# A change to a kernel

A Trainium2 kernel in raw Bass. Each change is traced through the code before it is run; then its result is given, and at the end why.

## The inputs

The reference program's inputs, by name, type and shape:

~~~text
L0_attn_x: float32 [8, 256, 128]
L0_attn_Wq: float32 [1024, 128]
L0_attn_Wk: float32 [1024, 128]
L0_attn_Wv: float32 [2048, 128]
L0_attn_Wb: float32 [16, 128]
L0_attn_Wa: float32 [16, 128]
L0_attn_A_log: float32 [16]
L0_attn_dt_bias: float32 [16]
L0_attn_Wo: float32 [128, 2048]
L0_attn_conv_q: float32 [1024, 4]
L0_attn_conv_k: float32 [1024, 4]
L0_attn_conv_v: float32 [2048, 4]
L0_ffn_weight: float32 [128, 128]
L1_attn_wq: float32 [128, 128]
L1_attn_wk: float32 [32, 128]
L1_attn_wv: float32 [32, 128]
L1_attn_wo: float32 [128, 128]
L1_ffn_Wr: float32 [8, 128]
L1_ffn_Wg: float32 [8, 512, 128]
L1_ffn_Wu: float32 [8, 512, 128]
L1_ffn_Wd: float32 [8, 128, 512]
~~~

## The kernel

This version passes the check below. Parts that the changes do not touch are left out, as marked.

~~~python
import concourse.bass as bass
from concourse import mybir
from contextlib import ExitStack
F32 = mybir.dt.float32
BF16 = mybir.dt.bfloat16
ALU = mybir.AluOpType
ACT = mybir.ActivationFunctionType
AX = mybir.AxisListType
NB, T, D = 8, 256, 128
H, DK, DV = 16, 64, 128
NE, DFF = 8, 512
NP = NB // 2
NT = 16
GH = 2
NG = H // GH
NJ = GH * 4
# ... lines 17 to 27 stand in the diff
        def sem(name):
            return ctx.enter_context(nc.semaphore(name))
        bank = [ctx.enter_context(nc.psum_tensor(f"bank{i}", [128, 512], F32)) for i in range(8)]
        X = sb("X", [128, NT, 128])
        ident = sb("ident", [128, 128])
        identb = sb("identb", [128, 128], BF16)
        emask = sb("emask", [128, 256])
        emaskb = sb("emaskb", [128, 2, 128], BF16)
        lmask = sb("lmask", [128, 2, 64])
        sel = sb("sel", [128, 30])
        wab = sb("wab", [128, 96])
        cst = sb("cst", [128, 1])
        nh = sb("nh", [128, 8])
        conv = sb("conv", [128, 32, 4])
        acst = sb("acst", [128, 5])
        WQ = sb("WQ", [128, 6144])
        wqkv = WQ[:, 0:4096]
        wo = WQ[:, 4096:6144].rearrange("p (h d) -> p h d", h=H)
        SM = sb("SM", [128, 6405])
        gB, gE = SM[96:112, 3072:3584], SM[96:112, 3584:4096]
        gx, gl, gc, gn, reset = (SM[0:80, o:o + 512] for o in (3072, 3584, 4096, 4608, 5120))
        TT = SM[:, 5888:6400].rearrange("p (t m) -> p t m", t=16)
        CS = SM[:, 5632:5888].rearrange("p (q k h) -> p q k h", q=NP, k=4)
        gate = SM[0:80, 6400:6405]
# ... lines 52 to 63 left out
        bmask = sb("bmask", [128, 64])
        idle = sb("idle", [128, 512], BF16)
        ones = sb("ones", [128, 32])
# ... lines 67 to 77 left out
        xT = sb("xnT", [128, 3, 512])
        xn = sb("xn", [128, 4, 128])
# ... lines 80 to 87 stand in the diff
        awk = W2[:, 1024:1280].rearrange("p (x c) -> p x c", x=2)
        awv, wr = W2[:, 1280:1312], W2[:, 1312:1320]
        tri = W2[:, 1320:1448].rearrange("p (t a b) -> p t a b", t=2, a=8)
# ... lines 91 to 99 stand in the diff
        QT = [SM[:, o:o + 1024].bitcast(BF16).rearrange("p (x m t) -> p x m t", x=2, m=4) for o in (2048, 3072)]
# ... lines 101 to 109 left out
        RG = [et[:, 0, :], et[:, 1, :], qb[:, 0, :], qb[:, 1, :]]
        CMP = flat(XP[:, :, :])[:, 0:256].rearrange("p (t a b) -> p t a b", t=4, a=8)
        CM2 = flat(XP[:, :, :])[:, 256:512].rearrange("p (t a b) -> p t a b", t=4, a=8)
# ... lines 113 to 122 stand in the diff
        s_nst, s_nag, s_nvar, s_nrs, s_nxn, s_ntr, s_nxT = (
            sem(f"s_n{n}") for n in ("st", "ag", "var", "rs", "xn", "tr", "xT"))
        s_kproj, s_kcopy, s_ktap, s_kconv, s_ktanh, s_kfin, s_ksq, s_ksel = (
            sem(f"s_k{n}") for n in ("proj", "copy", "tap", "conv", "tanh", "fin", "sq", "sel"))
        s_vproj, s_vcopy, s_vtap, s_vconv, s_vtanh, s_vfin, s_vtr, s_vV = (
            sem(f"s_v{n}") for n in ("proj", "copy", "tap", "conv", "tanh", "fin", "tr", "V"))
        s_gab, s_gd, s_ga, s_gn, s_gl, s_gs = (sem(f"s_g{n}") for n in ("ab", "d", "a", "n", "l", "s"))
        s_cst, s_cs, s_mk, s_gk, s_exp, s_am = (sem(f"s_{n}") for n in ("cst", "cs", "mk", "gk", "exp", "am"))
        s_bi, s_su, s_tt, s_i0, s_iy, s_ix, s_ia, s_ip, s_ib, s_ic, s_in, s_id, s_yfd, s_yfo, s_yfc = (
            sem(f"s_{n}") for n in ("bi", "su", "tt", "i0", "iy", "ix", "ia", "ip", "ib", "ic", "in", "id", "yfd", "yfo", "yfc"))
        s_bo = [sem(f"s_bo{a}") for a in range(4)]
        s_u1p, s_u1, s_v2p, s_v2, s_u2p, s_u2 = (sem(f"s_{n}") for n in ("u1p", "u1", "v2p", "v2", "u2p", "u2"))
        s_o, s_osq, s_ot, s_ms, s_mt, s_r1, s_r2, s_wo, s_x = (
            sem(f"s_{n}") for n in ("o", "osq", "ot", "ms", "mt", "r1", "r2", "wo", "x"))
        s_sgn, s_sgp, s_sgx = sem("s_sgn"), sem("s_sgp"), sem("s_sgx")
        s_one = sem("s_one")
        (s_ak, s_akv, s_akb, s_aq, s_a1, s_ay, s_a2, s_ad, s_bm, s_bx, s_tp, s_cm, s_ct, s_cq, s_de, s_dx, s_sm, s_dv, s_dc,
# ... lines 140 to 146 stand in the diff
        def squares_of(t):
# ... lines 148 to 171 left out
        NORMS = [(a, p, 4 * p, 4, xT[:, p % 3, :]) for a, p in
# ... lines 173 to 178 left out
        NI = {(a, i): k for k, (a, i, _, _, _) in enumerate(NORMS)}
# ... lines 180 to 198 left out
        STEPS += [("turn", k) for k in range(4)] + [("exp", a) for a in range(6)] + [("sum", 0), ("exp", 6), ("pv", 0)]
        STEPS += [("exp", a) for a in range(7, 12)] + [("sum", 1), ("pv", 1), ("fin", 0)]
        DSTEPS = [(0, g, 0) for g in range(4)] + [(1, g, t) for g in range(4) for t in range(2)]
# ... lines 202 to 212 stand in the diff
            q, i = (it - SH * ch) // NA, (it - SH * ch) % NA
            return (q,) + STEPS[i] if 0 <= q < NP and i < len(STEPS) else (0, "none", 0)
        USE5 = []
# ... lines 216 to 223 stand in the diff
                    USE5.append((kind, 2 * q + ch, k))
            if it in NORM_AT:
                USE5.append(NORM_AT[it])
# ... lines 227 to 230 left out
        def read5(use):
# ... lines 232 to 243 stand in the diff
        @block.sync
        def _(e):
            e.dma_start(X[:, :, :], x_d.rearrange("b (c p) d -> p (b c) d", p=128)).then_inc(l_x, 16)
            e.dma_start(ident[:, :], ident_d).then_inc(l_id, 16)
            e.dma_start(conv[:, :, :], conv_d).then_inc(l_cv, 16)
            e.dma_start(wqkv, wqkv_d).then_inc(l_wq, 16)
# ... lines 250 to 262 stand in the diff
                    e.dma_start(ahead[p, :, :, k, :], gn[32 * k + 32:32 * k + 48, :].rearrange("h (b t) -> h b t", b=2)).then_inc(s_row, 16)
                e.wait_ge(s_row, 32 * p + 32)
            def spread(n, i):
# ... lines 266 to 268 left out
                if i < 4:
                    e.dma_start(EX[:, i, :], ahead[p, h:h + 1, i // 2, :, :].rearrange("o k t -> o (k t)").to_broadcast([128, 512])).then_inc(s_ring[i // 4], 16)
                else:
                    e.dma_start(EX[:, i, :].rearrange("p (x t) -> p x t", x=4),
                                ahead[p, h:h + 1, :, :, 128:256].rearrange("o b k t -> o (b k) t").to_broadcast([128, 4, 128])).then_inc(s_ring[i // 4], 16)
# ... lines 274 to 285 left out
            def weights():
                e.wait_ge(s_gk, 3 * (NN - 2))
                for dst, src in ((flat(awq), awq_d), (flat(awk), awk_d), (awv, awv_d), (wr, wr_d), (flat(tri), tri_d), (amask, amask_d),
                                 (flat(awo), awo_d)):
                    e.dma_start(dst, src).then_inc(l_aw, 16)
# ... lines 291 to 296 stand in the diff
                    for i in range(6):
                        spread(n + 1, i)
# ... lines 299 to 313 stand in the diff
            def norm(key, b, free, value):
                i = NI[key]
                _, _, _, w, _ = NORMS[i]
                e.wait_ge(s_nxn, i + 1)
                if i != 1:
                    e.wait_ge(free, value)
                if i:
                    e.wait_ge(s_nxT, i)
                for k in range(w):
                    ins = e.transpose(b[:, k * 128:(k + 1) * 128], xn[:, k, :], ident[:, :])
                ins.then_inc(s_ntr, 1)
            def gap_wait(s):
# ... lines 326 to 328 left out
                key = gap(s, "norm")
# ... lines 330 to 568 left out
            def att(ch, it):
                q, kind, k = step(it, ch)
# ... lines 571 to 667 left out
            def router(p):
                x = xT[:, (p + 1) % 2, :]
                e.wait_ge(s_nxT, NI["ex", p] + 1)
                e.wait_ge(*free5(("router", p)))
# ... lines 672 to 724 stand in the diff
                first, n = MORE[s] if s in MORE else (0, 0)
# ... lines 726 to 791 left out
        def _(e):
            def norm(key):
                i = NI[key]
                _, _, _, w, home = NORMS[i]
                e.wait_ge(s_ntr, i + 1)
                b = bank[0] if i != 1 and i <= NI["at", 0] else bank[5]
                return e.activation(home[:, 0:w * 128], b[:, 0:w * 128], ACT.Copy).then_inc(s_nxT, 1)
# ... lines 799 to 903 left out
            for t in range(NK0):
# ... lines 905 to 915 left out
                if t == 13:
                    norm(("l0", 1))
                if t == NK0 - 2:
                    lengths1(0)
# ... lines 920 to 926 stand in the diff
            exp(0, 0)
            exp(0, 1)
            def split1(q, ch, i):
# ... lines 930 to 936 left out
                e.activation(ab[ch][f % 2].bitcast(BF16)[:, 0:512], kb[ch] if i == 0 else bankP(q, ch)[:, :], ACT.Copy).then_inc(s_a1[ch], 1)
# ... lines 938 to 941 left out
            def att(ch, it):
                q, kind, k = step(it, ch)
# ... lines 944 to 950 left out
                elif kind == "exp":
# ... lines 952 to 954 left out
                        e.wait_ge(s_dv[ch], 2 * q + 1)
# ... lines 956 to 976 stand in the diff
                    norm(NORM_AT[it])
# ... lines 978 to 1033 left out
        def _(e):
            def norm(key, part=0):
                i = NI[key]
                _, _, t0, w, _ = NORMS[i]
                if part == 2:
                    pass
                elif key[0] == "sg":
                    e.wait_ge(s_x, 8 * NG * (key[1] + 1))
                elif key[0] == "at":
                    e.wait_ge(s_sgx, key[1] + 1)
                s = st[:, i % 2, :]
                st6, mv, rs = (s[:, o:o + k * 4].rearrange("p (k w) -> p k w", k=4) for o, k in ((0, 6), (24, 2), (32, 2)))
                if part < 2:
                    for k in range(w):
                        ins = e.bn_stats(st6[:, k, :], X[:, t0 + k, :])
                    ins.then_inc(s_nst, 1)
                if part == 1:
                    return
                e.wait_ge(s_nst, i + 1)
                for k in range(w):
                    ins = e.bn_aggr(mv[:, k, :], st6[:, k, :])
                ins.then_inc(s_nag, 1)
                e.wait_ge(s_nag, i + 1)
                e.tensor_scalar(rs[:, 0:w, 0], mv[:, 0:w, 1], 1e-5, None, ALU.add).then_inc(s_nvar, 1)
            def norm2(key):
                i = NI[key]
                _, _, t0, w, _ = NORMS[i]
                s = st[:, i % 2, :]
                mv, rs = (s[:, o:o + k * 4].rearrange("p (k w) -> p k w", k=4) for o, k in ((24, 2), (32, 2)))
# ... lines 1063 to 1068 stand in the diff
            def k2(t):
# ... lines 1070 to 1072 left out
            def tap(c, y, ct, s_c, v, k):
                if k:
                    e.wait_ge(s_c, 3 * v + k)
                e.scalar_tensor_tensor(c, y[:, :, k:k + 256], conv[:, ct, k:k + 1], c, ALU.mult, ALU.add).then_inc(s_c, 1)
# ... lines 1077 to 1128 left out
            def am(n, i):
                q = 6 * n + i
                part, hh = i // 2, i % 2
# ... lines 1132 to 1212 left out
            for t in range(NK0):
# ... lines 1214 to 1218 left out
                if t == 3:
                    e.wait_ge(s_gexp, 1)
                    e.tensor_scalar(gate[:, 4:5], gate[:, 3:4], gate[:, 2:3], None, ALU.mult).then_inc(s_set, 1)
# ... lines 1222 to 1226 left out
                if t == 10:
                    e.wait_ge(s_set, NS_SET)
                    e.wait_ge(l_rs, 16)
                    for k in range(5):
                        gates2(0, k)
# ... lines 1232 to 1239 stand in the diff
                src = kb[ch] if i == 0 else bankP(q, ch)[:, :]
                e.wait_ge(s_a1[ch], f + 1)
                e.scalar_tensor_tensor(yb[ch][f % 2], ab[ch][f % 2].bitcast(BF16)[:, 0:512], acst[:, c:c + 1], src,
                                       ALU.mult, ALU.add).then_inc(s_ay[ch], 1)
# ... lines 1244 to 1267 left out
            def att(ch, it):
                q, kind, k = step(it, ch)
# ... lines 1270 to 1299 left out
                elif kind == "sum":
                    e.wait_ge(s_sm[ch], 2 * q + k + 1)
                    e.reciprocal(RC[ch], b5[:, :]).then_inc(s_b5, 1)
                elif kind == "pv":
# ... lines 1304 to 1307 left out
                    e.tensor_tensor(CT[ch][:, k, :], b[:, :], RC[ch], ALU.mult).then_inc(s_dc[ch], 1)
                elif kind == "fin":
                    e.wait_ge(s_eo[ch], q + 1)
# ... lines 1311 to 1317 stand in the diff
                e.tensor_copy(LG[:, :, :], bank[5][:, 0:32].rearrange("p (t e) -> p t e", t=4)).then_inc(s_rd, 1)
                e.wait_ge(s_rd, a + 1)
                e.tensor_reduce(S1[:, :], LG[:, :, :], AX.X, ALU.max).then_inc(s_rd, 1)
# ... lines 1321 to 1328 stand in the diff
                e.reciprocal(S1[:, :], S1[:, :]).then_inc(s_rd, 1)
                e.wait_ge(s_rd, a + 5)
                e.tensor_tensor(SC[:, :, :], SC[:, :, :], S1[:, :].unsqueeze(2).to_broadcast([128, 4, 8]), ALU.mult).then_inc(s_rd, 1)
                e.wait_ge(s_rd, a + 6)
                other = SC[:, :, :].unsqueeze(2).to_broadcast([128, 4, 8, 8])
                own = SC[:, :, :].unsqueeze(3).to_broadcast([128, 4, 8, 8])
                e.tensor_tensor(CMP, other, own, ALU.is_ge)
                e.tensor_tensor(CM2, other, own, ALU.is_gt).then_inc(s_rd, 1)
                e.wait_ge(s_rd, a + 7)
                for t in range(4):
                    e.tensor_tensor(CMP[:, t], CMP[:, t], tri[:, 0], ALU.mult)
                    ins = e.tensor_tensor(CM2[:, t], CM2[:, t], tri[:, 1], ALU.mult)
                ins.then_inc(s_rd, 1)
                e.wait_ge(s_rd, a + 8)
                e.tensor_tensor(CMP, CMP, CM2, ALU.add).then_inc(s_rd, 1)
# ... lines 1344 to 1375 stand in the diff
                    for ch in range(2):
                        e.wait_ge(*read5(("fin", 2 * p + ch, 0)))
                    norm(("ex", p))
                if it + 1 in NORM_EX:
                    norm2(NORM_EX[it + 1])
                if it + 5 in NORM_AT:
                    norm(NORM_AT[it + 5])
# ... lines 1383 to 1403 stand in the diff
                has_k, has_g, has_i, has_j, has_w = LAG < s < NN, 0 <= g < NN, 0 <= i < NN, 0 <= j < NN, w >= 0
# ... lines 1405 to 1464 left out
        def _(e):
            def norm(key):
                i = NI[key]
                _, _, _, w, _ = NORMS[i]
                rs = st[:, i % 2, 32:40].rearrange("p (k w) -> p k w", k=4)
                e.wait_ge(s_nvar, i + 1)
                if i:
                    e.wait_ge(s_nrs, i)
                e.tensor_tensor(rs[:, 0:w, 0], rs[:, 0:w, 0], nh[:, 0:w], ALU.pow).then_inc(s_nrs, 1)
# ... lines 1474 to 1480 stand in the diff
            def substitute(n):
# ... lines 1482 to 1495 left out
            def masks(n):
                em = emask[:, :].rearrange("p (k t) -> p k t", k=2)
# ... lines 1498 to 1507 left out
            for s in range(LAG, NN + LAG + 3):
# ... lines 1509 to 1519 left out
                    e.memset(SM[:, 4608:5120], 0.0).then_inc(s_one, 1)
# ... lines 1521 to 1528 stand in the diff
    from concourse import mybir as _mybir
    from concourse.bass_utils import run_bass_kernel_spmd as _run
    i = {k: np.asarray(v) for k, v in inputs.items()}
    c = np.ascontiguousarray
    f4 = np.float32
    r = np.arange(128)
    arrays = {
# ... lines 1536 to 1538 left out
        "wo": i["L0_attn_Wo"].T.reshape(16, 128, 128).transpose(1, 0, 2),
        "sgn": i["L0_ffn_weight"].T,
        "awq": i["L1_attn_wq"].T.reshape(128, 2, 2, 4, 8).transpose(0, 1, 3, 2, 4).reshape(128, 128),
# ... lines 1542 to 1550 stand in the diff
    for lv in range(6):
# ... lines 1552 to 1555 left out
    sel = (np.arange(30)[None, :] - 14 == s // 64).astype(f4)
    wab = np.zeros((128, 96), f4)
    gate = np.zeros((80, 3), f4)
# ... lines 1559 to 1562 left out
    reset = np.ones((80, 512), f4)
    reset[:, ::256] = 0
    e = np.arange(8)
    tri = np.stack([e[None, :] < e[:, None], e[None, :] > e[:, None]]).astype(f4)
    part = np.array([[0, 0, 1, 0, 2, 1], [0, 1, 0, 2, 0, 1]])
    acst = np.zeros((128, 5), f4)
# ... lines 1569 to 1573 left out
    acst[[48, 49, 50, 112, 113, 114], 4] = 1
    arrays |= {
# ... lines 1576 to 1578 left out
        "emask": np.concatenate([np.where(t <= s, f4(-1e30), f4(0)), np.where(t < s, f4(-1e30), f4(0))], axis=1),
        "lmask": lm,
        "sel": sel,
# ... lines 1582 to 1587 stand in the diff
        w = np.zeros((128, arrays[k].shape[1] // 8, 64), f4)
        w[:, :, :48] = np.tile(arrays[k].reshape(128, -1, 8), (1, 1, 6))
        arrays[k] = w.reshape(128, -1)
    w = np.zeros((4, 32, 4, 128), f4)
    w[:, :8] = i["L1_attn_wo"].T.reshape(4, 4, 8, 128).transpose(0, 2, 1, 3)
# ... lines 1593 to 1600 stand in the diff
    args = [nc.dram_tensor(k, v.shape, _mybir.dt.from_np(v.dtype), kind="ExternalInput").ap() for k, v in arrays.items()]
    out = nc.dram_tensor("out_0_dram", (NB, T, D), _mybir.dt.float32, kind="ExternalOutput").ap()
# ... lines 1603 to 1605 left out
~~~

## The check

Each version is built for the chip and then run in the instruction-level simulator with its race detector on. The run must end, and the outputs must be finite and agree with the reference within bounds. A version can fail by a data race, a semaphore race, a deadlock, NaN or inf, wrong values, a read of memory that it has not written, or a refusal by the build. The simulator fills memory that was never written with NaN and refuses most reads of bytes that still belong to an earlier tile.

## Change 1, to the kernel above

~~~diff
--- before.py
+++ after.py
@@ -17,11 +17,13 @@
 NN = NP * NG
 RK = 10
 LAG = 9
+NTL = (4 * 128 * 2 + 127 * NE) // 128
+NWT = 4
 def flat(a):
     names = "abcde"[:len(a.shape) - 1]
     return a.rearrange("p " + " ".join(names) + " -> p (" + " ".join(names) + ")")
 def program(nc, x_d, wqkv_d, conv_d, wab_d, gate_d, wo_d, sgn_d, awq_d, awk_d, awv_d, awo_d,
-            wr_d, wg_d, wu_d, wd_d, acst_d, ident_d, bmask_d, emask_d, lmask_d, sel_d, reset_d, tri_d, amask_d, out_d):
+            wr_d, wall_d, acst_d, ident_d, bmask_d, emask_d, lmask_d, sel_d, reset_d, tri_d, amask_d, disp_d, out_d):
     with ExitStack() as ctx:
         def sb(name, shape, dt=F32):
             return ctx.enter_context(nc.sbuf_tensor(name, shape, dt))
@@ -80,8 +82,9 @@
         st = sb("st", [128, 2, 40])
         RR = sb("RR", [128, 2, 4, GH])
         KQf = flat(KQ[:, :, :, :, :])
-        wg = KQf[:, 0:4096].rearrange("p (e f) -> p e f", e=NE)
-        wu = KQf[:, 4096:8192].rearrange("p (e f) -> p e f", e=NE)
+        WT = [KQf[:, 1536 * i:1536 * i + 1536] for i in range(NWT)]
+        disp = KQf[:, 6144:6421]
+        ahead_of, all_ones, kvs, pidx, kv128 = disp[:, 0:128], disp[:, 128:256], disp[:, 256:272], disp[:, 272:273], disp[:, 273:277]
         W2 = KQf[:, 8192:10240]
         sgn = sb("sgn", [128, 128])
         awq = W2[:, 0:1024].rearrange("p (x c) -> p x c", x=8)
@@ -91,9 +94,27 @@
         amask = W2[:, 1448:1512]
         amaskT = amask.bitcast(BF16)
         awo = W2[:, 1512:2024].rearrange("p (m n) -> p m n", m=4)
-        wd = WQ[:, 0:4096].rearrange("p (e f d) -> p e f d", e=NE, f=4)
+        XS = WQ[:, 0:128 * NTL].rearrange("p (k d) -> p k d", d=128)
+        XE = WQ[:, 2048:2048 + 128 * NTL]
+        YG = WQ[:, 4096:5120].rearrange("p (a t d) -> p a t d", a=2, t=4)
+        R01 = WQ[:, 5120:5184].rearrange("p (a t e) -> p a t e", a=2, t=4)
+        M01 = WQ[:, 5184:5248].rearrange("p (a t e) -> p a t e", a=2, t=4)
+        SEL = WQ[:, 5248:5280].rearrange("p (t e) -> p t e", t=4)
+        SL = WQ[:, 5280:5312].rearrange("p (t e) -> p t e", t=4)
+        TL, ST8, EN = (WQ[:, o:o + 8] for o in (5312, 5320, 5328))
+        SF = WQ[:, 5336:5344].rearrange("p (a t) -> p a t", a=2)
+        EK = WQ[:, 5344:5344 + NTL]
+        T84 = WQ[:, 5360:5392].rearrange("p (e k) -> p e k", e=8)
+        T88 = WQ[:, 5392:5456].rearrange("p (a b) -> p a b", a=8)
+        TK8 = WQ[:, 5456:5456 + 8 * NTL].rearrange("p (k e) -> p k e", e=8)
+        WAB = WQ[:, 5584:5600].rearrange("p (q a t) -> p q a t", q=2, a=2)
+        SLOT = WQ[:, 5600:5616].bitcast(mybir.dt.int32).rearrange("p (q a t) -> p q a t", q=2, a=2)
+        ROW = WQ[:, 5616:5648].bitcast(mybir.dt.int32).rearrange("p (q k) -> p q k", q=2)
+        xs = nc.dram_tensor("xs", (128 * NTL, 128), F32, kind="Internal").ap()
+        ys = nc.dram_tensor("ys", (128 * NTL, 128), F32, kind="Internal").ap()
         AMf = flat(AMt[:, :, :, :, :])
-        HB = [AMf[:, 4096 + i * 512:4608 + i * 512] for i in range(8)]
+        HB = [AMf[:, 4096 + i * 512:4608 + i * 512] for i in range(4)]
+        YS = AMf[:, 6144:6144 + 128 * NTL].rearrange("p (k d) -> p k d", d=128)
         Vf, YFf, kyf, vyf = flat(Vt[:, :, :, :, :]), flat(YF[:, :, :]), flat(ky[:, :, :, :]), flat(vy[:, :, :, :])
         PT = [[AMf[:, i * 512:(i + 1) * 512] for i in range(8)], [Vf[:, i * 512:(i + 1) * 512] for i in range(8)]]
         MXP = [SM[:, o:o + 1024].bitcast(BF16).rearrange("p (c x m n) -> p c x m n", c=2, x=2, m=4) for o in (0, 1024)]
@@ -113,10 +134,10 @@
         LG = sb("LG", [128, 4, 8])
         SC = sb("SC", [128, 4, 8])
         S1 = sb("S1", [128, 4])
-        CB = sb("CB", [128, 2, 4, 8])
-        (l_x, l_id, l_wq, l_cv, l_wab, l_gate, l_sel, l_em, l_idp, l_lm, l_rs, l_wo, l_ac, l_sgn) = (
-            sem(f"l_{n}") for n in ("x", "id", "wq", "cv", "wab", "gate", "sel", "em", "idp", "lm", "rs", "wo", "ac", "sgn"))
-        l_aw, l_gu, l_wd = sem("l_aw"), [sem(f"l_gu{i}") for i in range(8)], sem("l_wd")
+        CB = sb("CB", [128, 4, 8])
+        (l_x, l_id, l_wq, l_cv, l_wab, l_gate, l_sel, l_msk, l_rs, l_wo, l_as) = (
+            sem(f"l_{n}") for n in ("x", "id", "wq", "cv", "wab", "gate", "sel", "msk", "rs", "wo", "as"))
+        l_aw, l_dp = sem("l_aw"), sem("l_dp")
         s_row, s_ring = sem("s_row"), [sem("s_ring0"), sem("s_ring1")]
         s_out = sem("s_out")
         s_set, s_zero, s_gexp = sem("s_set"), sem("s_zero"), sem("s_gexp")
@@ -140,7 +161,9 @@
          s_eo) = ([sem(f"s_{n}0"), sem(f"s_{n}1")] for n in (
              "ak", "akv", "akb", "aq", "a1", "ay", "a2", "ad", "bm", "bx", "tp", "cm", "ct", "cq", "de", "dx", "sm", "dv", "dc", "eo"))
         s_b5 = sem("s_b5")
-        s_rp, s_rd, s_re, s_cb = (sem(f"s_{n}") for n in ("rp", "rd", "re", "cb"))
+        s_rp, s_rd, s_re, s_ps = (sem(f"s_{n}") for n in ("rp", "rd", "re", "ps"))
+        s_z, s_sc, s_xl, s_xp, s_xc, s_yc, s_yd, s_yg = (sem(f"s_{n}") for n in ("z", "sc", "xl", "xp", "xc", "yc", "yd", "yg"))
+        s_wt = [sem(f"s_wt{i}") for i in range(NWT)]
         s_g, s_u, s_rg, s_h, s_dn, s_xe = (sem(f"s_{n}") for n in ("g", "u", "rg", "h", "dn", "xe"))
         def ct_of(t):
             return (1 - t % 2) * 8 + (t // 2) % 8
@@ -202,11 +225,14 @@
         SH, NA = 8, 40
         ITEMS = {}
         for p in range(NP):
-            for k in range(36):
-                ITEMS[NA * (p + 1) + 13 + (10 * k // 9 if p < NP - 1 else k)] = (p, k)
-        NIT = max(ITEMS) + 1
+            for k in range(2 * NTL + 1):
+                ITEMS[NA * (p + 1) + 23 + k] = (p, k)
+        NORM_EX = {NA * (p + 1) + 10: ("ex", p) for p in range(NP)}
+        R1, R2, R3, R4, R5, R6 = 1, 3, 6, 7, 12, 48
+        NIT = NA * NP + 10 + R6 + 1
+        def behind(it, k):
+            return NORM_EX[it - k][1] if it - k in NORM_EX else None
         NORM_AT = {NA * q + 33: ("at", q + 1) for q in range(NP - 1)}
-        NORM_EX = {NA * (p + 1) + 10: ("ex", p) for p in range(NP)}
         MORE = {NN + LAG: (0, 8), NN + LAG + 1: (8, 10), NN + LAG + 2: (18, 8)}
         DRAIN = 26
         def step(it, ch):
@@ -216,8 +242,10 @@
         for it in range(NIT):
             if it in NORM_EX:
                 USE5.append(NORM_EX[it])
-            if it - 1 in NORM_EX:
-                USE5.append(("router", NORM_EX[it - 1][1]))
+            if behind(it, R1) is not None:
+                USE5.append(("router", behind(it, R1)))
+            if behind(it, R3) is not None:
+                USE5.append(("places", behind(it, R3)))
             for ch in range(2):
                 q, kind, k = step(it, ch)
                 if kind in ("kv", "sum", "fin"):
@@ -232,12 +260,15 @@
             if use[0] in ("at", "ex"):
                 return s_nxT, NI[use] + 1
             if use[0] == "router":
-                return s_rd, 11 * use[1] + 1
+                return s_rd, ND * use[1] + 1
+            if use[0] == "places":
+                return s_rd, ND * use[1] + 24
             return s_b5, len([u for u in USE5[:USE5.index(use) + 1] if u[0] in ("kv", "sum", "fin")])
         def free5(use):
             i = USE5.index(use)
             return read5(USE5[i - 1]) if i else (s_am, 6 * NN)
         NS_SET = 9
+        ND = 32
         NSU = 29
         NK0 = 2 * LAG + 2
         block = ctx.enter_context(nc.Block())
@@ -250,13 +281,13 @@
             e.dma_start(wab[:, :], wab_d).then_inc(l_wab, 16)
             e.dma_start(gate[:, 0:3], gate_d).then_inc(l_gate, 16)
             e.dma_start(sel[:, :], sel_d).then_inc(l_sel, 16)
-            e.dma_start(emask[:, :], emask_d).then_inc(l_em, 16)
-            e.dma_start(bmask[:, :], bmask_d).then_inc(l_idp, 16)
-            e.dma_start(lmask[:, :, :], lmask_d[:, 4:6, :]).then_inc(l_lm, 16)
+            e.dma_start(emask[:, :], emask_d).then_inc(l_msk, 16)
+            e.dma_start(bmask[:, :], bmask_d).then_inc(l_msk, 16)
+            e.dma_start(lmask[:, :, :], lmask_d[:, 4:6, :]).then_inc(l_msk, 16)
             e.dma_start(reset, reset_d).then_inc(l_rs, 16)
             e.dma_start(wo, wo_d).then_inc(l_wo, 16)
-            e.dma_start(acst[:, :], acst_d).then_inc(l_ac, 16)
-            e.dma_start(sgn[:, :], sgn_d).then_inc(l_sgn, 16)
+            e.dma_start(acst[:, :], acst_d).then_inc(l_as, 16)
+            e.dma_start(sgn[:, :], sgn_d).then_inc(l_as, 16)
             def lengths(p):
                 e.wait_ge(s_gs, p + 1)
                 for k in range(2):
@@ -291,6 +322,11 @@
             lengths(0)
             for i in range(6):
                 spread(0, i)
+            e.wait_ge(s_set, NS_SET - 1)
+            for k in range(0, NTL, 2):
+                m = min(2, NTL - k)
+                e.dma_start(xs.rearrange("(p r) d -> p r d", p=128)[:, k:k + m, :],
+                            idle[:, 0:256 * m].bitcast(F32).rearrange("p (r d) -> p r d", d=128)).then_inc(s_z, 16)
             for n in range(NN):
                 if n + 1 < NN:
                     if (n + 1) % NG == 0: lengths((n + 1) // NG)
@@ -299,15 +335,30 @@
                 blocks(n)
                 if n == NN - 3: weights()
             e.wait_ge(s_gk, 3 * NN)
-            for i in range(4):
-                e.dma_start(wg[:, 2 * i:2 * i + 2, :], wg_d[:, 2 * i:2 * i + 2, :]).then_inc(l_gu[2 * i], 16)
-                e.dma_start(wu[:, 2 * i:2 * i + 2, :], wu_d[:, 2 * i:2 * i + 2, :]).then_inc(l_gu[2 * i + 1], 16)
-            e.wait_ge(s_vproj, 2 * NN)
-            e.dma_start(wd, wd_d).then_inc(l_wd, 16)
-            for t in range(NT):
-                p, k = t // 4, t % 4
-                e.wait_ge(s_xe, 4 * (NE * p + NE - 1) + k + 1)
-                e.dma_start(out_d[t // 2, (t % 2) * 128:(t % 2) * 128 + 128, :], X[:, t, :]).then_inc(s_out, 16)
+            e.dma_start(disp, disp_d).then_inc(l_dp, 16)
+            def rows_in(p):
+                e.wait_ge(s_sc, 128 * p + 128)
+                e.wait_ge(s_xp, 4 * p)
+                for b in range(4):
+                    w = min(4, NTL - 4 * b)
+                    e.dma_start(XS[:, 4 * b:4 * b + w, :],
+                                xs[512 * b:512 * b + 128 * w, :].rearrange("(k s) d -> s k d", s=128)).then_inc(s_xl, 16)
+            def result(p, k):
+                e.wait_ge(s_yc, NTL * p + k + 1)
+                if k == 0:
+                    e.wait_ge(s_yg, 128 * p)
+                e.dma_start(ys[128 * k:128 * k + 128, :], YS[:, k, :]).then_inc(s_yd, 16)
+            def put(p):
+                for k in range(4):
+                    t = 4 * p + k
+                    e.wait_ge(s_xe, 8 * p + 4 + k + 1)
+                    e.dma_start(out_d[t // 2, (t % 2) * 128:(t % 2) * 128 + 128, :], X[:, t, :]).then_inc(s_out, 16)
+            for p in range(NP):
+                rows_in(p)
+                for k in range(NTL):
+                    result(p, k)
+                    if p and k == 3: put(p - 1)
+            put(NP - 1)
             e.wait_ge(s_out, 16 * NT)
         @block.tensor
         def _(e):
@@ -672,53 +723,90 @@
                 for k in range(4):
                     ins = e.matmul(bank[5][:, k * 8:k * 8 + 8], x[:, k * 128:(k + 1) * 128], wr, start=True, stop=True)
                 ins.then_inc(s_rp, 1)
-            def gu(p, ex, jj):
-                x = xT[:, (p + 1) % 2, :]
-                f = 32 * p + 4 * ex + jj
-                if p == 0 and jj == 0 and ex % 2 == 0:
-                    e.wait_ge(l_gu[ex], 16)
-                    e.wait_ge(l_gu[ex + 1], 16)
-                if f >= 2:
-                    e.wait_ge(s_rg, f - 1)
-                elif f == 0:
+            def places(p):
+                if p == 0:
+                    e.wait_ge(l_dp, 16)
+                e.wait_ge(s_rd, ND * p + 11)
+                e.wait_ge(*free5(("places", p)))
+                e.matmul(bank[5][:, 0:32], ahead_of, SEL[:, :, :].rearrange("p t e -> p (t e)"), start=True, stop=False, skip_group_check=True)
+                for t in range(3):
+                    e.matmul(bank[5][:, 8 * t + 8:32].rearrange("p (t e) -> p t e", e=8), all_ones,
+                             SEL[:, t:t + 1, :].to_broadcast([128, 3 - t, 8]), start=False, stop=t == 2, skip_group_check=True)
+                for t in range(4):
+                    ins = e.matmul(bank[5][:, 32:40], all_ones, SEL[:, t, :], start=t == 0, stop=t == 3, skip_group_check=True)
+                ins.then_inc(s_ps, 1)
+            def turn(p):
+                e.wait_ge(s_xl, 64 * p + 64)
+                if p:
+                    e.wait_ge(s_rg, NTL * p)
+                    e.wait_ge(s_h, NTL * p)
+                else:
                     e.wait_ge(s_vV, 2 * NN)
                     e.wait_ge(s_dc[0], 2)
                     e.wait_ge(*read5(("fin", 1, 0)))
-                e.matmul(bank[f % 2][:, :], wg[:, ex, jj * 128:(jj + 1) * 128], x, start=True, stop=True).then_inc(s_g, 1)
+                for b in range(4):
+                    for k in range(4 * b, min(4 * b + 4, NTL)):
+                        ins = e.transpose(bank[b][:, (k % 4) * 128:(k % 4) * 128 + 128], XS[:, k, :], ident[:, :])
+                    ins.then_inc(s_xp, 1)
+            def gate_mm(p, k):
+                f = NTL * p + k
+                if k == 0:
+                    e.wait_ge(s_xc, 4 * p + 4)
+                e.wait_ge(s_wt[f % NWT], 16 * (f // NWT) + 16)
+                if f >= 2:
+                    e.wait_ge(s_rg, f - 1)
+                for jj in range(4):
+                    ins = e.matmul(bank[f % 2][:, jj * 128:jj * 128 + 128], WT[f % NWT][:, jj * 128:jj * 128 + 128],
+                                   XE[:, 128 * k:128 * k + 128], start=True, stop=True)
+                ins.then_inc(s_g, 1)
+            def up_mm(p, k):
+                f = NTL * p + k
                 if f >= 2:
                     e.wait_ge(s_h, f - 1)
-                e.matmul(bank[2 + f % 2][:, :], wu[:, ex, jj * 128:(jj + 1) * 128], x, start=True, stop=True).then_inc(s_u, 1)
-            def down(p, ex, k):
-                d = 8 * p + ex
-                if k == 0:
-                    if d == 0:
-                        e.wait_ge(l_wd, 16)
-                    if d:
-                        e.wait_ge(s_xe, 4 * d)
+                for jj in range(4):
+                    ins = e.matmul(bank[2 + f % 2][:, jj * 128:jj * 128 + 128], WT[f % NWT][:, 512 + jj * 128:640 + jj * 128],
+                                   XE[:, 128 * k:128 * k + 128], start=True, stop=True)
+                ins.then_inc(s_u, 1)
+            def down_mm(p, k, part):
+                f = NTL * p + k
+                if part[0] == 0:
+                    if f >= 4:
+                        e.wait_ge(s_yc, f - 3)
                     else:
                         e.wait_ge(s_sgx, NP)
-                    e.wait_ge(s_h, 4 * d + 4)
-                for jj in range(4):
-                    ins = e.matmul(bank[4][:, k * 128:(k + 1) * 128], HB[(4 * d + jj) % 8][:, k * 128:(k + 1) * 128],
-                                   wd[:, ex, jj, :], start=jj == 0, stop=jj == 3)
-                if k == 3:
+                    e.wait_ge(s_h, f + 1)
+                for jj in part:
+                    ins = e.matmul(bank[4][:, (f % 4) * 128:(f % 4) * 128 + 128], HB[f % 4][:, jj * 128:jj * 128 + 128],
+                                   WT[f % NWT][:, 1024 + jj * 128:1152 + jj * 128], start=jj == 0, stop=jj == 3)
+                if part[-1] == 3:
                     ins.then_inc(s_dn, 1)
+            def expert(p, n):
+                k = n // 2
+                if n == 2 * NTL:
+                    down_mm(p, NTL - 1, range(4))
+                elif n % 2 == 0:
+                    gate_mm(p, k)
+                    if k: down_mm(p, k - 1, range(2))
+                else:
+                    up_mm(p, k)
+                    if k: down_mm(p, k - 1, range(2, 4))
             def iteration(it):
                 if it in NORM_EX:
                     norm(NORM_EX[it], bank[5], *free5(NORM_EX[it]))
-                if it - 1 in NORM_EX:
-                    router(NORM_EX[it - 1][1])
+                if behind(it, R1) is not None:
+                    router(behind(it, R1))
+                if behind(it, R3) is not None:
+                    places(behind(it, R3))
+                if behind(it, R5) is not None:
+                    turn(behind(it, R5))
                 att(0, it)
                 if 0 < it < NA + 13:
                     warm()
-                p, k = ITEMS[it] if it in ITEMS else (0, 36)
-                if k < 32:
-                    gu(p, k // 4, k % 4)
+                if it in ITEMS:
+                    expert(*ITEMS[it])
                 att(1, it)
                 if DRAIN <= it < NA + 13:
                     warm()
-                if 4 <= k < 36:
-                    down(p, k // 4 - 1, k % 4)
                 if it in NORM_AT:
                     norm(NORM_AT[it], bank[5], *free5(NORM_AT[it]))
             def more(s, k):
@@ -920,7 +1008,7 @@
             ktanh(NK0 - 1)
             ksq(NK0 - 2)
             ksq(NK0 - 1)
-            e.wait_ge(l_sgn, 16)
+            e.wait_ge(l_as, 32)
             e.activation(sgn[:, :], sgn[:, :], ACT.Sign).then_inc(s_sgn, 1)
             e.wait_ge(s_zero, 3)
             sources(0)
@@ -956,21 +1044,40 @@
                     elif q:
                         e.wait_ge(s_dv[ch], 2 * q)
                     e.activation(PT[ch][f % 8], bankP(q, ch)[:, :], ACT.Exp, scale=8.0 ** -0.5).then_inc(s_dx[ch], 1)
-            def relu(p, ex, jj):
-                f = 32 * p + 4 * ex + jj
+            def relu(p, k):
+                f = NTL * p + k
                 e.wait_ge(s_g, f + 1)
                 if f >= 4:
                     e.wait_ge(s_h, f - 3)
                 e.activation(RG[f % 4], bank[f % 2][:, :], ACT.Relu).then_inc(s_rg, 1)
+            def ycopy(p, k):
+                f = NTL * p + k
+                e.wait_ge(s_dn, f + 1)
+                if p:
+                    e.wait_ge(s_yd, 16 * NTL * p)
+                e.activation(YS[:, k, :], bank[4][:, (f % 4) * 128:(f % 4) * 128 + 128], ACT.Copy).then_inc(s_yc, 1)
+            def expert(p, n):
+                k = n // 2
+                if n == 2 * NTL:
+                    ycopy(p, NTL - 1)
+                elif n % 2 == 0:
+                    relu(p, k)
+                elif k:
+                    ycopy(p, k - 1)
+            def turn(p):
+                for b in range(2):
+                    e.wait_ge(s_xp, 4 * p + b + 1)
+                    e.activation(XE[:, 512 * b:512 * b + 512], bank[b][:, :], ACT.Copy).then_inc(s_xc, 1)
             def iteration(it):
                 if it in NORM_EX:
                     norm(NORM_EX[it])
+                if behind(it, R5) is not None:
+                    turn(behind(it, R5))
                 att(0, it)
-                p, k = ITEMS[it] if it in ITEMS else (0, 36)
-                if k < 32:
-                    relu(p, k // 4, k % 4)
-                if it - 2 in NORM_EX:
-                    e.wait_ge(s_rd, 11 * NORM_EX[it - 2][1] + 3)
+                if it in ITEMS:
+                    expert(*ITEMS[it])
+                if behind(it, 2) is not None:
+                    e.wait_ge(s_rd, ND * behind(it, 2) + 3)
                     e.activation(SC[:, :, :], LG[:, :, :], ACT.Exp).then_inc(s_re, 1)
                 att(1, it)
                 if it in NORM_AT:
@@ -1063,6 +1170,10 @@
                 e.wait_ge(s_nrs, i + 1)
                 if i:
                     e.wait_ge(s_ntr, i)
+                if key[0] == "at" and key[1] >= 2:
+                    e.wait_ge(s_sc, 128 * (key[1] - 1))
+                if key == ("ex", NP - 1):
+                    e.wait_ge(s_sc, 128 * (NP - 1))
                 for k in range(w):
                     ins = e.tensor_scalar(xn[:, k, :], X[:, t0 + k, :], mv[:, k, 0:1], rs[:, k, 0:1], ALU.subtract, ALU.mult)
                 ins.then_inc(s_nxn, 1)
@@ -1232,8 +1343,7 @@
                 if t == NK0 - 3:
                     lengths1(0)
             kfin(NK0 - 1)
-            for w in (l_idp, l_lm):
-                e.wait_ge(w, 16)
+            e.wait_ge(l_msk, 48)
             def split1(q, ch, i):
                 f = 5 * q + i
                 c = 2 if i == 0 else 0
@@ -1311,7 +1421,7 @@
                     e.tensor_tensor(X[:, 2 * j:2 * j + 2, :], X[:, 2 * j:2 * j + 2, :], b5[:, 0:256].rearrange("p (t n) -> p t n", t=2),
                                     ALU.add).then_inc(s_b5, 1)
             def router(p):
-                a = 11 * p
+                a = ND * p
                 if p == 0:
                     e.wait_ge(l_aw, 112)
                 e.wait_ge(s_rp, p + 1)
@@ -1321,8 +1431,8 @@
                 e.wait_ge(s_rd, a + 2)
                 e.tensor_tensor(LG[:, :, :], LG[:, :, :], S1[:, :].unsqueeze(2).to_broadcast([128, 4, 8]), ALU.subtract).then_inc(s_rd, 1)
             def router2(p):
-                a, r = 11 * p, 10 * p
-                C = CB[:, p % 2]
+                a = ND * p
+                C = CB[:, :, :]
                 e.wait_ge(s_re, p + 1)
                 e.tensor_reduce(S1[:, :], SC[:, :, :], AX.X, ALU.add).then_inc(s_rd, 1)
                 e.wait_ge(s_rd, a + 4)
@@ -1344,32 +1454,75 @@
                 e.wait_ge(s_rd, a + 9)
                 e.tensor_reduce(C, CMP, AX.X, ALU.add).then_inc(s_rd, 1)
                 e.wait_ge(s_rd, a + 10)
-                e.scalar_tensor_tensor(C, C, 1.5, SC[:, :, :], ALU.is_lt, ALU.mult).then_inc(s_rd, 1)
+                e.tensor_scalar(R01[:, 0], C, 0.0, None, ALU.is_equal)
+                e.tensor_scalar(R01[:, 1], C, 1.0, None, ALU.is_equal)
+                e.tensor_scalar(SEL, C, 1.5, None, ALU.is_lt).then_inc(s_rd, 1)
                 e.wait_ge(s_rd, a + 11)
-                e.tensor_reduce(S1[:, :], C, AX.X, ALU.add).then_inc(s_cb, 1)
-                e.wait_ge(s_cb, 4 * p + 1)
-                e.tensor_scalar(S1[:, :], S1[:, :], 1.1920928955078125e-07, None, ALU.add).then_inc(s_cb, 1)
-                e.wait_ge(s_cb, 4 * p + 2)
-                e.reciprocal(S1[:, :], S1[:, :]).then_inc(s_cb, 1)
-                e.wait_ge(s_cb, 4 * p + 3)
-                e.tensor_tensor(C, C, S1[:, :].unsqueeze(2).to_broadcast([128, 4, 8]), ALU.mult).then_inc(s_cb, 1)
-            def hidden(p, ex, jj):
-                f = 32 * p + 4 * ex + jj
+                e.tensor_tensor(C, SEL, SC[:, :, :], ALU.mult).then_inc(s_rd, 1)
+                e.wait_ge(s_rd, a + 12)
+                e.tensor_reduce(S1[:, :], C, AX.X, ALU.add).then_inc(s_rd, 1)
+                e.wait_ge(s_rd, a + 13)
+                e.tensor_scalar(S1[:, :], S1[:, :], 1.1920928955078125e-07, None, ALU.add).then_inc(s_rd, 1)
+                e.wait_ge(s_rd, a + 14)
+                e.reciprocal(S1[:, :], S1[:, :]).then_inc(s_rd, 1)
+                e.wait_ge(s_rd, a + 15)
+                e.tensor_tensor(C, C, S1[:, :].unsqueeze(2).to_broadcast([128, 4, 8]), ALU.mult).then_inc(s_rd, 1)
+                e.wait_ge(s_rd, a + 16)
+                e.tensor_tensor(M01, R01, C.unsqueeze(1).to_broadcast([128, 2, 4, 8]), ALU.mult).then_inc(s_rd, 1)
+                e.wait_ge(s_rd, a + 17)
+                e.tensor_reduce(WAB[:, p % 2], M01, AX.X, ALU.add).then_inc(s_rd, 1)
+            def places(p):
+                a = ND * p
+                pos = bank[5][:, 0:32].rearrange("p (t e) -> p t e", t=4)
+                e.wait_ge(s_ps, p + 1)
+                e.tensor_tensor(T84, bank[5][:, 32:40].unsqueeze(2).to_broadcast([128, 8, 4]),
+                                kv128.unsqueeze(1).to_broadcast([128, 8, 4]), ALU.is_gt).then_inc(s_rd, 1)
+                e.wait_ge(s_rd, a + 19)
+                e.tensor_reduce(TL, T84, AX.X, ALU.add).then_inc(s_rd, 1)
+                e.wait_ge(s_rd, a + 20)
+                e.tensor_tensor(T88, TL.unsqueeze(1).to_broadcast([128, 8, 8]), tri[:, 0], ALU.mult).then_inc(s_rd, 1)
+                e.wait_ge(s_rd, a + 21)
+                e.tensor_reduce(ST8, T88, AX.X, ALU.add).then_inc(s_rd, 1)
+                e.wait_ge(s_rd, a + 22)
+                e.tensor_tensor(EN, ST8, TL, ALU.add).then_inc(s_rd, 1)
+                e.scalar_tensor_tensor(SL, ST8.unsqueeze(1).to_broadcast([128, 4, 8]), 128.0, pos, ALU.mult, ALU.add).then_inc(s_rd, 1)
+                e.wait_ge(s_rd, a + 24)
+                e.tensor_tensor(M01, R01, SL.unsqueeze(1).to_broadcast([128, 2, 4, 8]), ALU.mult).then_inc(s_rd, 1)
+                e.wait_ge(s_rd, a + 25)
+                e.tensor_reduce(SF, M01, AX.X, ALU.add).then_inc(s_rd, 1)
+                e.wait_ge(s_rd, a + 26)
+                e.tensor_copy(SLOT[:, p % 2], SF).then_inc(s_rd, 1)
+                e.tensor_tensor(TK8, EN.unsqueeze(1).to_broadcast([128, NTL, 8]),
+                                kvs[:, 0:NTL].unsqueeze(2).to_broadcast([128, NTL, 8]), ALU.is_le).then_inc(s_rd, 1)
+                e.wait_ge(s_rd, a + 28)
+                e.tensor_reduce(EK, TK8, AX.X, ALU.add).then_inc(s_rd, 1)
+                e.wait_ge(s_rd, a + 29)
+                e.tensor_scalar(EK, EK, NE - 1.0, 128.0, ALU.min, ALU.mult).then_inc(s_rd, 1)
+                e.wait_ge(s_rd, a + 30)
+                e.tensor_scalar(EK, EK, pidx, None, ALU.add).then_inc(s_rd, 1)
+                e.wait_ge(s_rd, a + 31)
+                e.tensor_copy(ROW[:, p % 2, 0:NTL], EK).then_inc(s_rd, 1)
+            def turn(p):
+                for b in range(2, 4):
+                    w = 128 * min(4, NTL - 4 * b)
+                    e.wait_ge(s_xp, 4 * p + b + 1)
+                    e.tensor_copy(XE[:, 512 * b:512 * b + w], bank[b][:, 0:w]).then_inc(s_xc, 1)
+            def hidden(p, k):
+                f = NTL * p + k
                 e.wait_ge(s_rg, f + 1)
                 e.wait_ge(s_u, f + 1)
-                if f >= 8:
-                    e.wait_ge(s_dn, (f - 8) // 4 + 1)
-                e.tensor_tensor(HB[f % 8], bank[2 + f % 2][:, :], RG[f % 4], ALU.mult).then_inc(s_h, 1)
-            def down(p, ex):
-                d = 8 * p + ex
-                e.wait_ge(s_dn, d + 1)
-                e.wait_ge(s_cb, 4 * p + 4)
-                for k in range(4):
-                    t = 4 * p + k
-                    if ex:
-                        e.wait_ge(s_xe, 4 * (d - 1) + k + 1)
-                    e.scalar_tensor_tensor(X[:, t, :], bank[4][:, k * 128:(k + 1) * 128], CB[:, p % 2, k, ex:ex + 1], X[:, t, :],
-                                           ALU.mult, ALU.add).then_inc(s_xe, 1)
+                if f >= 4:
+                    e.wait_ge(s_dn, f - 3)
+                e.tensor_tensor(HB[f % 4], bank[2 + f % 2][:, :], RG[f % 4], ALU.mult).then_inc(s_h, 1)
+            def total(p):
+                e.wait_ge(s_yg, 128 * p + 128)
+                for a in range(2):
+                    for k in range(4):
+                        if a:
+                            e.wait_ge(s_xe, 8 * p + k + 1)
+                        t = 4 * p + k
+                        e.scalar_tensor_tensor(X[:, t, :], YG[:, a, k, :], WAB[:, p % 2, a, k:k + 1], X[:, t, :],
+                                               ALU.mult, ALU.add).then_inc(s_xe, 1)
             def iteration(it):
                 if it + 3 in NORM_EX:
                     p = NORM_EX[it + 3][1]
@@ -1383,21 +1536,24 @@
                 if it + 2 in NORM_AT:
                     norm2(NORM_AT[it + 2])
                 att(0, it)
-                if it - 1 in NORM_EX:
-                    router(NORM_EX[it - 1][1])
-                if it - 3 in NORM_EX:
-                    router2(NORM_EX[it - 3][1])
-                p, k = ITEMS[it] if it in ITEMS else (0, 36)
-                if k < 32:
-                    hidden(p, k // 4, k % 4)
+                if behind(it, R1) is not None:
+                    router(behind(it, R1))
+                if behind(it, R2) is not None:
+                    router2(behind(it, R2))
+                if behind(it, R4) is not None:
+                    places(behind(it, R4))
+                if behind(it, R5) is not None:
+                    turn(behind(it, R5))
+                if it in ITEMS and ITEMS[it][1] % 2 and ITEMS[it][1] < 2 * NTL:
+                    hidden(ITEMS[it][0], ITEMS[it][1] // 2)
                 att(1, it)
-                if 4 <= k < 36 and k % 4 == 3:
-                    down(p, k // 4 - 1)
+                if behind(it, R6) is not None:
+                    total(behind(it, R6))
             def more(s, k):
                 first, n = MORE[s] if s in MORE else (0, 0)
                 if k < n:
                     iteration(first + k)
-            e.wait_ge(l_ac, 16)
+            e.wait_ge(l_as, 32)
             STEP_AT = {3: (0,), 4: (1,), 5: (2,), 6: (3,), 7: (4,)}
             for s in range(LAG, NN + LAG + 3):
                 g, i, j, w = s - LAG, s - LAG - 1, s - LAG - 2, s - LAG - 3
@@ -1474,7 +1630,7 @@
             e.wait_ge(s_set, 2)
             norm(("l0", 0))
             e.wait_ge(s_set, NS_SET - 1)
-            e.wait_ge(l_em, 16)
+            e.wait_ge(l_msk, 48)
             e.tensor_copy(emaskb[:, :, :], emask[:, :].rearrange("p (k t) -> p k t", k=2)).then_inc(s_zero, 1)
             e.memset(YF[:, :, :], 0.0).then_inc(s_zero, 1)
             e.memset(SU[:, :], 0.0).then_inc(s_zero, 1)
@@ -1521,8 +1677,41 @@
                 if g + 1 < NN: masks(g + 1)
                 if g < NN: substitute(g)
             e.wait_ge(s_r2, NN)
-            for key in [k[:2] for k in NORMS[NI["sg", NP - 1]:]]:
+            def scatter(p):
+                e.wait_ge(s_rd, ND * p + 27)
+                e.wait_ge(s_z, 16 * ((NTL + 1) // 2))
+                e.wait_ge(s_xl, 64 * p)
+                for t in range(4):
+                    for a in range(2):
+                        e.indirect_dma_start(out=xs, out_offset=bass.IndirectOffsetOnAxis(ap=SLOT[:, p % 2, a, t:t + 1], axis=0),
+                                             in_=xn[:, t, :], in_offset=None).then_inc(s_sc, 16)
+            def weights(p, tiles):
+                e.wait_ge(s_rd, ND * p + 32)
+                for k in tiles:
+                    f = NTL * p + k
+                    if f >= NWT:
+                        e.wait_ge(s_dn, f - NWT + 1)
+                    else:
+                        e.wait_ge(s_gk, 3 * NN)
+                    e.indirect_dma_start(out=WT[f % NWT], out_offset=None, in_=wall_d,
+                                         in_offset=bass.IndirectOffsetOnAxis(ap=ROW[:, p % 2, k:k + 1], axis=0)).then_inc(s_wt[f % NWT], 16)
+            def back(p):
+                e.wait_ge(s_yd, 16 * NTL * (p + 1))
+                if p:
+                    e.wait_ge(s_xe, 8 * p)
+                for a in range(2):
+                    for t in range(4):
+                        e.indirect_dma_start(out=YG[:, a, t, :], out_offset=None, in_=ys,
+                                             in_offset=bass.IndirectOffsetOnAxis(ap=SLOT[:, p % 2, a, t:t + 1], axis=0)).then_inc(s_yg, 16)
+            for key in (("sg", NP - 1), ("at", 1)):
                 norm(key)
+            for p in range(NP):
+                norm(("ex", p))
+                scatter(p)
+                weights(p, range(0, 6))
+                if p + 2 < NP: norm(("at", p + 2))
+                weights(p, range(6, NTL))
+                back(p)
 def kernel(**inputs):
     import numpy as np
     import concourse.bacc as _bacc
@@ -1542,9 +1731,9 @@
         "awk": i["L1_attn_wk"].T,
         "awv": i["L1_attn_wv"].T,
         "wr": i["L1_ffn_Wr"].T,
-        "wg": i["L1_ffn_Wg"].transpose(2, 0, 1),
-        "wu": i["L1_ffn_Wu"].transpose(2, 0, 1),
-        "wd": i["L1_ffn_Wd"].transpose(2, 0, 1).reshape(4, 128, 8, 128).transpose(1, 2, 0, 3),
+        "wall": np.concatenate([i["L1_ffn_Wg"].transpose(0, 2, 1), i["L1_ffn_Wu"].transpose(0, 2, 1),
+                                i["L1_ffn_Wd"].transpose(0, 2, 1).reshape(8, 4, 128, 128).transpose(0, 2, 1, 3).reshape(8, 128, 512)],
+                               axis=2).reshape(1024, 1536),
     }
     s, t = r[:, None], r[None, :]
     lm = np.zeros((128, 6, 64), f4)
@@ -1582,6 +1771,8 @@
         "wab": wab,
         "gate": gate,
         "reset": reset,
+        "disp": np.concatenate([s < t, np.ones((128, 128)), np.broadcast_to(np.arange(16), (128, 16)), s,
+                                np.broadcast_to(128 * np.arange(4), (128, 4))], axis=1).astype(f4),
         "tri": np.broadcast_to(tri, (128, 2, 8, 8)).reshape(128, 128),
     }
     for k in ("awq", "awk"):
@@ -1593,8 +1784,8 @@
     arrays["awo"] = w.reshape(128, 512)
     bits = (np.where(s < t, f4(-1e30), f4(0)).view(np.uint32) >> 16).astype(np.uint16)
     arrays["amask"] = c(bits).view(np.float32)
-    order = ("x", "wqkv", "conv", "wab", "gate", "wo", "sgn", "awq", "awk", "awv", "awo", "wr", "wg", "wu", "wd", "acst", "ident",
-             "bmask", "emask", "lmask", "sel", "reset", "tri", "amask")
+    order = ("x", "wqkv", "conv", "wab", "gate", "wo", "sgn", "awq", "awk", "awv", "awo", "wr", "wall", "acst", "ident",
+             "bmask", "emask", "lmask", "sel", "reset", "tri", "amask", "disp")
     arrays = {k: arrays[k] for k in order}
     nc = _bacc.Bacc("TRN2", target_bir_lowering=False, num_devices=1)
     arrays = {f"in_{k}_dram": c(v) for k, v in arrays.items()}
~~~

### Trace

**1. The diff in order.**
- Constants: NTL = (1024 + 1016)//128 = 15, NWT = 4. Arguments lose wg, wu and wd, and gain wall and disp.
- KQf now holds WT[0..3] and disp. WQ holds XS, XE, YG and the routing scratch. DRAM gains xs and ys. AMf holds 4 HB slots and YS.
- CB loses a dimension. Load semaphores are merged (l_msk, l_as). s_cb, l_gu and l_wd go; l_dp, s_ps, s_z, s_sc, s_xl, s_xp, s_xc, s_yc, s_yd, s_yg and s_wt arrive.
- Schedule: ITEMS, NORM_EX, R1 to R6, NIT and bank 5 uses with "places". ND = 32.
- Sync: zeroing of xs, rows_in, result, put.
- Tensor: places, turn, gate_mm, up_mm, down_mm on banks 0 to 5.
- Scalar: relu, ycopy, turn.
- Vector: extra waits in norm2, router2, places, turn, hidden, total.
- Pool: scatter, weights, back, placed among the late norms.
- Host: wall, disp, order.

**2. Views.** XS ends at 1920 and XE at 3968. EK covers 5344:5359, T84 and T88 reach 5456, TK8 ends at 5576, WAB is 5584:5600, SLOT ends at 5616, ROW has 2*16 = 32 words and ends at 5648. WQ has 6144. WT ends at 6144, where disp begins, and disp is 128+128+16+1+4 = 277 wide, ending at 6421, below W2 at 8192. YS ends at 8064, and the old HB reached 8192 in the same AMf. No overlap among live views here.

**3. Count of s_rd.** The router gives 1 to 3. router2 gives 4 to 10, then SEL 11, C 12, S1 13, 14, 15, C 16, M01 17, WAB 18. places gives T84 19, TL 20, T88 21, ST8 22, EN 23, SL 24, M01 25, SF 26, SLOT 27, TK8 28, EK 29, 30, 31, ROW 32. That equals ND. scatter waits for 27 and weights for 32, which match SLOT and ROW. read5 of "places" is 24, the last read of bank 5 (SL). Consistent.

**4. Accumulation in places.** Do the two groups in bank 5 spoil each other? The first matmul writes columns 0:32 with start, the next three add over 8:32, 16:32 and 24:32. Only then does the group on 32:40 start. The PSUM page of the Trainium skill says a first matmul clears bits over the bank, not data; the first group has finished, so its sums stay.

**5. Buffer xn under the scatter.** scatter(p) reads xn asynchronously. norm2 of ("at", 2) waits `s_sc, 128 * (key[1] - 1)` = 128, which is 8 scatters of 16. ("ex", 3) waits for 384. ("ex", 1) and ("ex", 2) follow at 2 and at 3. Closed.

**6. Completion counts of DMAs.** s_z is awaited at 16*8 = 128, the total of 8 DMAs; s_xl at 64 per pair; l_msk at 48; l_as at 32; s_yd at 240 per pair. All are full totals. Each s_wt slot has one load in flight, since the next waits for `s_dn, f - NWT + 1`. These do not fall to the shared-semaphore trap that the Trainium skill's DMA page describes.

**7. Schedule with numbers.** NORM_EX = {50: ex0, 90: ex1, 130: ex2, 170: ex3}. ITEMS for p = 0 run over k = 0..30 at it = 63..93; for p = 1 at 103..133. NORM_AT: 33, 73, 113. turn(0) is at 62, total(0) at 50 + 48 = 98.

**8. Pool order against this schedule, first part.** Pool runs `norm(("ex", p))`, scatter, weights 0..5, norm at p+2, weights 6..14, `back(p)`, then the next p. For p = 0, weights 4 and 5 need s_dn 1 and 2. Tile 1 ends with down_mm part 2..3 at n = 5, it = 68. Vector does norm(at2) at it 68 and norm2(at2) at it 71, so Pool's norm arrives while Tensor can still supply s_dn = 2: hidden(1) is at n = 3, it = 66. No cycle there.

**9. Pool order, second part.** The next stop is `back(0)`: `e.wait_ge(s_yd, 16 * NTL * (p + 1))` = 240, so all 15 result tiles must be in ys. Only after it does Pool issue norm(("ex", 1)), which increments s_nrs for ex1. Who needs that s_nrs, and when? Vector: `if it + 1 in NORM_EX: norm2(NORM_EX[it + 1])`, so at it = 89 it runs norm2(("ex", 1)), whose first wait is `e.wait_ge(s_nrs, i + 1)`.

**10. Can 240 be reached before Vector passes it = 89?** Result 14 needs `s_yc, 15`. ycopy(0, 14) needs s_dn 15. down_mm(0, 14) needs `e.wait_ge(s_h, f + 1)` = 15. s_h is raised by Vector's hidden(0, k) at n = 2k+1, it = 64 + 2k. hidden(0, 13) is at it = 90 and hidden(0, 14) at it = 92. When Vector stands at it = 89, the last one issued is hidden(0, 12) at it = 88, so s_h = 13. norm2 also comes ahead of hidden inside an iteration.

So s_dn stops at 13, s_yc at 13 and s_yd at 13*16 = 208, below 240.

**11. Is there another source of s_nrs?** The printed increment is in Pool's norm, one per norm; each also waits `s_nrs, i`, so the value before norm ex1 is exactly i. Vector's queue is strict FIFO in the Trainium skill, so hidden(13) cannot pass the wait. The cycle is: Vector norm2(ex1) waits for Pool norm(ex1), behind back(0), behind s_yd 240, behind hidden(13) and hidden(14) on Vector. It does not depend on timing or data.

Before the change, Pool's late loop held only norms, with no dependence on expert results, so this edge is new.

**12. Remaining places, briefly.** T84 gives ceil(count/128) for counts up to 512, and the tile sum is at most 15. idle[:, 0:512] bitcast gives 256 floats for two rows. Pool touches no PSUM in the new lines. WQ reuse at it = 53 follows `s_r2, NN` on Pool only for Pool; Vector's ordering after wo rests on partly omitted lines. The order of ("at", 0) before ("sg", 3) lies in an omitted list.

**13. Weighing.** Nothing earlier in the printed lines fails on its own. The cycle of steps 9 to 11 is met on every schedule at iteration 89. The forecast is a deadlock, with Vector, Pool, Tensor and Sync waiting on each other during the first pair's last two expert tiles.

Verdict before the run: it deadlocks (chance of passing: 4 in 100).

### Result

The version failed with a data race.

~~~text
PsumBankConflict: PSUM bank conflict (core 0): PE WRITE(bank4) and the earlier Activation READ(bank4) both use PSUM bank 4, partitions 0-31, and nothing orders them: the earlier instruction is Activation instruction #1208 and engine PE is only synchronized with Activation instructions through #1207.
Prior Instruction I-12632 : ACT Activation wait:S[s_dn]>=1 out=[dt.float32@AM_set+6144:[[9216, 128], [1, 128]]] in=[dt.float32@bank4_set:[[512, 128], [1, 128]], 0, 1, 0] func=ActivationFunctionType.Copy  update:S[s_yc]++1
Current Instruction I-7887 :  PE Matmult wait:S[s_h]>=2 out=[dt.float32@bank4_set+128:[[512, 128], [1, 128]]] in=[dt.float32@KQ_set+2560:[[10240, 128], [1, 128]], dt.float32@AM_set+4608:[[9216, 128], [1, 128]]] start_tensor_calc=True stop_tensor_calc=False tile_size=(128, 128) tile_position=(0, 0) 
~~~

## Trying a fix

PE's I-7887 is a matmul of `down_mm` for f = 1: it waits for s_h 2 and writes bank4 from column 128. The earlier I-12632 is `ycopy` for f = 0, waiting for s_dn 1 and reading columns 0 to 127. Columns `(f % 4) * 128` are disjoint but share bank 4, and the changed wait, `if f >= 4` with `s_yc, f - 3`, protects only column reuse. PE knows Activation only through #1207; the read is #1208. Each down product must wait for every earlier copy, s_yc = f. Separate banks would need a bank that is free, so the wait is the smaller repair. Steps 9 to 11 hold too: Pool's `back(0)` before `norm(("ex", 1))` closes a cycle, so each ex norm must precede the previous pair's `back`.

~~~diff
--- before.py
+++ after.py
@@ -771,6 +771,6 @@
                 f = NTL * p + k
                 if part[0] == 0:
-                    if f >= 4:
-                        e.wait_ge(s_yc, f - 3)
+                    if f:
+                        e.wait_ge(s_yc, f)
                     else:
                         e.wait_ge(s_sgx, NP)
@@ -1704,12 +1704,12 @@
                         e.indirect_dma_start(out=YG[:, a, t, :], out_offset=None, in_=ys,
                                              in_offset=bass.IndirectOffsetOnAxis(ap=SLOT[:, p % 2, a, t:t + 1], axis=0)).then_inc(s_yg, 16)
-            for key in (("sg", NP - 1), ("at", 1)):
+            for key in (("sg", NP - 1), ("at", 1), ("ex", 0)):
                 norm(key)
             for p in range(NP):
-                norm(("ex", p))
                 scatter(p)
                 weights(p, range(0, 6))
                 if p + 2 < NP: norm(("at", p + 2))
                 weights(p, range(6, NTL))
+                if p + 1 < NP: norm(("ex", p + 1))
                 back(p)
 def kernel(**inputs):
~~~

`ycopy` k-1 stands at n = 2k+1 and `down_mm` k begins at n = 2k+2, so the stricter wait adds no cycle in the printed order. Pool needs s_dn 11 before norm ex1; PE supplies it at it = 86, ahead of Vector's norm2 at 89. `back(0)` then gets s_yd 240 by it = 93, before `total(0)` at 98. The norm order is unchanged. Later pairs repeat this shifted by 40. Omitted attention lines and never-reached second-pair code remain the risk. Chance of passing: 80 in 100.

The patched version passed the check.

The run passed, so bank 4 is ordered and no cycle is met in the simulator; the patched version was not run on a chip. The wait cures the collision: it rules out only the overlap of a down product with the copy of the tile before it, which the bank rule forbids. The Pool move cures the cycle of steps 9 to 11, but no run tested either hunk alone, and no run showed that deadlock. The printed lines show no other place to mend.

## Why change 1 failed

The deciding rule, on the PSUM page of the Trainium skill, goes by bank and 32-partition quadrant, not by column. Before the change, `down` waited for `s_xe` 4 * d before an expert's first product, and Vector read the bank only after the last product, by `s_dn`.

A chip can be harmed: the skill page measured a TensorE write against a ScalarE read at disjoint columns as `PSUM_COLLISION`, with mostly wrong data read, in runs where the two streams overlapped.

The trace in hindsight. No step visited bank 4; step 1 only listed "banks 0 to 5", and step 13 assumed "Nothing earlier in the printed lines fails on its own". Following f = 1 would have shown it: `down_mm(p, k - 1, range(2))` runs at n = 4, it = 67, with no `s_yc` wait, against ycopy(0, 0) from n = 3. This precedes it = 89.

The cycle of steps 9 to 11 stands in the printed code of the failing version, but was not run, since the race stopped it.

Step 10 miscounted. Tensor stalls at the top of it = 90 in `norm(NORM_EX[it])`, and the second half of down_mm(0, 12) belongs to n = 27, it = 90. So `s_dn` stops at 12 and `s_yd` at 192, not 13 and 208; the cycle is unaffected, but three tiles of the pair are then unfinished, not the last two that step 13 names.

To carry over. Where a change rotates matmul outputs through column slices of one PSUM bank, check that each new write is ordered, by a wait of its own or by a chain of waits, against every access by another engine to any slice of that bank in the same 32-partition quadrant, not just to the slice being reused. Do this for the first tiles too, before ranking a later deadlock as first.
